# A change to a kernel

A Trainium2 kernel in raw Bass. Each change is traced through the code before it is run; then its result is given, and at the end why.

## The inputs

From the reference program:

~~~python
kernel_name = 'mk_audio_tower_d2_tok_audfeat2048_r4_93aef8'
~~~

The reference program's inputs, by name, type and shape:

~~~text
x: float32 [16, 750, 512]
L0_attn_W_dt_in: float32 [64, 512]
L0_attn_W_dt_out: float32 [512, 64]
L0_attn_b_dt_out: float32 [512]
L0_attn_W_B: float32 [16, 512]
L0_attn_W_C: float32 [16, 512]
L0_attn_D: float32 [512]
L0_attn_A_log: float32 [512, 16]
L0_ffn_w_gate: float32 [2048, 512]
L0_ffn_w_up: float32 [2048, 512]
L0_ffn_w_down: float32 [512, 2048]
L1_attn_W_in: float32 [512, 1536]
L1_attn_b_in: float32 [1536]
L1_attn_W_out: float32 [512, 512]
L1_attn_b_out: float32 [512]
L1_attn_gamma: float32 [512]
L1_attn_beta: float32 [512]
L1_ffn_W1: float32 [2048, 512]
L1_ffn_W2: float32 [512, 2048]
~~~

## The kernel

This version passes the check below. Parts that the changes do not touch are left out, as marked.

~~~python
import math
import numpy as np
import concourse.bass as bass
from concourse import mybir
from contextlib import ExitStack
# ... lines 6 to 12 stand in the diff
    AX = mybir.AxisListType.X
    BATCH, C3, D = x.shape
    SEQ = C3 // 3
    PAIRS = BATCH // 2
    TK = SEQ // 2
    NT = 4
    TOK = NT * TK
    P = 128
    KC = D // P
# ... lines 22 to 24 left out
    FF = w_gate.shape[0]
    FC = FF // P
# ... lines 27 to 32 left out
    SOFT_SCALE = 1.0 / math.sqrt(SEQ)
    RSQRT_SEED = 1597463007.0
# ... lines 35 to 40 stand in the diff
        def sb(name, shape, dt=fp32):
            return ctx.enter_context(nc.sbuf_tensor(name, shape, dt))
        def sem(name):
            return ctx.enter_context(nc.semaphore(name))
        gate8 = sb("gate8", [P, KC, FF], fp8)
        up8 = sb("up8", [P, KC, FF], fp8)
        down8 = sb("down8", [P, FC, D], fp8)
        win = sb("win", [P, KC, 3 * D])
        wout = sb("wout", [P, KC, D])
        wproj = sb("wproj", [P, KC, PJ])
        wdt = sb("wdt", [RANK, D])
        ident = sb("ident", [P, P])
        identb = sb("identb", [P, P], bf16)
        ones = sb("ones", [P, P])
        cosb = sb("cosb", [TK, 2, P])
        sinb = sb("sinb", [TK, 2, P])
        bkv = sb("bkv", [TK, 2 * D])
        bout = sb("bout", [TK, D])
# ... lines 59 to 76 left out
        rsum = sb("rsum", [P, KC])
        rinv = sb("rinv", [P, KC])
        u = sb("u", [P, KC, TOK])
        dt = sb("dt", [P, KC, TOK])
        yacc = sb("yacc", [P, KC, TOK])
        decay = sb("decay", [P, NA, GN, TOK])
        sx = sb("sx", [P, NBUF, GN, TOK])
        lg = sx[:, :, :, :].rearrange("p a b n -> p (a b) n")
        bb = sb("bb", [P, 2, GN, TOK])
        cb = sb("cb", [P, 2, GN, TOK])
        hB = sb("hB", [TK, NT, D])
        Z = sb("Z", [P, 4, D])
        X = sb("X", [P, 4, D])
        M = sb("M", [P, 2048])
        N = sb("N", [P, 2048])
        zB = Z[0:TK]
        pbuf = [Z[0:TK].rearrange("p a b -> p (a b)"), N[0:TK, :]]
        xq = X[:, 0:2, :].rearrange("p a b -> p (a b)").bitcast(bf16).rearrange("p (k t) -> p k t", k=KC)
        xT = X[:, :, 0:TOK]
        pq = M[0:TK, 0:1024].bitcast(bf16)
        zq = pq.rearrange("p (a b) -> p a b", a=NT)
        pT = M[:, 1024:2048].bitcast(bf16).rearrange("p (f t) -> p f t", f=FC)
        kv = [N[0:TK, n * 1024:(n + 1) * 1024].rearrange("p (a b) -> p a b", a=2) for n in range(2)]
        rot = [M[0:TK, n * 512:(n + 1) * 512].rearrange("p (a b) -> p a b", a=2) for n in range(2)]
        rt1 = M[0:TK, 1536:1792].rearrange("p (a b) -> p a b", a=2)
# ... lines 102 to 107 stand in the diff
        ob = X[0:TK]
        stT = sb("stT", [TK, 2, 6]); mvT = sb("mvT", [TK, 2, 2]); rT = sb("rT", [TK, 4, 2])
        stB = sb("stB", [TK, NT, 6]); mvB = sb("mvB", [TK, NT, 2]); rB = sb("rB", [TK, 4, 8])
        cB = sb("cB", [TK, 8, NT])
# ... lines 112 to 117 stand in the diff
        small_in = sem("small_in")
        wload = [sem(f"wload{n}") for n in range(2)]
        wfree = [sem(f"wfree{n}") for n in range(2)]
        wsum_pe, wmean_ps = sem("wsum_pe"), sem("wmean_ps")
# ... lines 122 to 127 stand in the diff
        et_ps, h_ps = sem("et_ps"), sem("h_ps")
        qkv_free = sem("qkv_free")
# ... lines 130 to 149 left out
        n_free = sem("n_free")
        m_free = sem("m_free")
        w1_in = [sem(f"w1_in{n}") for n in range(2)]
# ... lines 153 to 164 stand in the diff
                res.append(step)
                for n, stream in enumerate(streams):
# ... lines 167 to 173 left out
            for n, stream in enumerate(streams):
                res += [step for step, _ in stream[at_[n]:]]
# ... lines 176 to 184 left out
        def steps_b(t):
            out_ = []
            def b_(share, *steps):
                for step in steps:
                    out_.append((step, share))
# ... lines 190 to 193 left out
            for j in range(NT + 2):
# ... lines 195 to 202 left out
                if j < NT:
                    b_(AT_G, ("G", j, 2), ("G", j, 3), ("Gl", j))
                if 0 < j <= NT:
                    b_(AT_G, ("Qp", j - 1), ("Qc", j - 1))
# ... lines 207 to 213 left out
            b_(AT_X1, ("X1",))
            t_(("T_in", 1))
            b_(0, *[("X_t", c, 1) for c in range(KC)])
            for j in range(NT + 1):
                if j < NT:
                    b_(AT_KV, ("KV", j))
                if j > 0:
                    b_(0, ("KP", j - 1))
                if j == 1:
                    t_(("T_ln", 0), ("T_st", 0), ("T_c", 0))
            b_(AT_Q, ("Qt", 0))
            t_(("T_v", 1))
            b_(AT_Q, ("Qt", 1))
            t_(("T_s", 1, 0))
            b_(AT_Q, ("Qt", 2))
# ... lines 229 to 235 stand in the diff
            t_(("T_s", 1, 2), ("T_s", 1, 3))
            b_(AT_O, ("O", 1), ("O", 2))
# ... lines 238 to 243 stand in the diff
                f = g - AHEAD
                if g < FC:
                    b_(AT_H, ("H", g))
# ... lines 247 to 259 stand in the diff
            for n in range(STEPS):
                if n % KC == 0 and n // KC + 1 < GROUPS:
# ... lines 262 to 264 left out
                out_ += [(("SC", n), 1)]
            return out_
# ... lines 267 to 273 stand in the diff
            if t and b:
                head += [("T_in", 0), ("T_v", 0)]
            head += [("A_t", j) for j in range(NT)] + [("F_f",)]
            if t and b:
                head += [("T_s", 0, 0), ("T_s", 0, 1)]
            head = [step for step in head if (s if step[0][0] == "F" else b)]
            body = merge(steps_b(t), steps_s() if s else []) if b else \
                merge(steps_w(w), steps_s() if s else [], steps_t() if t else [])
            if not s:
                body = [step for step in body if step[0] != "HB"]
            tail = [] if b or not s else [("HB",)]
            for j in range(NT):
# ... lines 286 to 296 stand in the diff
                rnd(i + 2, i + 1, i)
            rnd(None, PAIRS - 1, PAIRS - 2)
            rnd(None, None, PAIRS - 1)
# ... lines 300 to 302 left out
        def _(sp):
            at = {}
# ... lines 305 to 309 left out
            for n in range(2):
                sp.sem_inc(w1_free[n], 1)
                sp.sem_inc(w2_free[n], 1)
            sp.sem_inc(out_st, 64)
            col = lambda v: v.rearrange("(c p) -> p c", p=P)
            loads = [(win[:, :, :], w_in.rearrange("(c p) n -> p c n", p=P)),
# ... lines 316 to 318 left out
                     (bkv[:, :], b_in[D:3 * D].partition_broadcast(TK)),
                     (bout[:, :], b_out.partition_broadcast(TK)),
                     (acoef[:, :, :], a_log.rearrange("(c p) n -> p c n", p=P)),
                     (dcol[:, :], col(d_skip)), (bdt[:, :], col(b_dt_out)), (bq[:, :], col(b_in[0:D])),
# ... lines 323 to 329 left out
            stage = [Z, X]
# ... lines 331 to 333 left out
            w2v = w2.rearrange("(c p) (f n) -> f p c n", p=P, f=FC)
# ... lines 335 to 339 left out
                sp.dma_start(stage[n % 2][:, :, :], views[n // 4][n % 4]).then_inc(wload[n % 2], 16)
# ... lines 341 to 350 stand in the diff
                sp.dma_start(stage[f % 2][:, 0, :], w1v[f]).then_inc(wt_in[f % 2], 16)
                sp.dma_start(stage[f % 2][:, 1, :].rearrange("p (c n) -> p c n", c=KC), w2v[f]).then_inc(wt_in[f % 2], 16)
                if f >= 1:
                    w_store(f - 1)
                if f == FC - 1:
                    w_store(f)
            def t_in(n):
                sp.wait_ge(qkv_free, 1)
                sp.sem_inc(qkv_free, -1)
                src = one(x.rearrange("(i b) (g p) n -> i b p g n", b=2, p=TK), at["t"])[:, n]
                sp.dma_start(qkv[0:TK, :, :], src.rearrange("a p g n -> (a p) g n")).then_inc(x_in, 16)
            def t_st(n):
                sp.wait_ge(h_sp, 1)
                sp.sem_inc(h_sp, -1)
                dst = one(h_dram, at["t"])[:, 2 * n:2 * n + 2].rearrange("a t p n -> p (a t) n")
# ... lines 366 to 369 left out
            def f_bc():
                sp.wait_ge(bc_sp, 1)
                sp.sem_inc(bc_sp, -1)
                sp.dma_start(one(bc_dram, at["s"]).rearrange("a r n -> (a r) n"), proj[RANK:PJ, :]).then_inc(bc_st, 16)
                sp.wait_ge(bc_st, 16)
                sp.sem_inc(bc_st, -16)
            def s_bc(g):
                sp.wait_ge(bc_free[g % 2], 1)
                sp.sem_inc(bc_free[g % 2], -1)
                for dst, r0 in ((bb, GN * g), (cb, NS + GN * g)):
                    src = one(bc_dram, at["s"])[:, r0:r0 + GN].rearrange("a r n -> (a r n)")
                    sp.dma_start(dst[:, g % 2].rearrange("p a n -> p (a n)"), src.partition_broadcast(P))\
                        .then_inc(bc_in[g % 2], 16)
            def load_hb():
                sp.wait_ge(n_free, 1)
                sp.sem_inc(n_free, -1)
                sp.dma_start(N[0:TK, :].rearrange("p (a b) -> p a b", a=NT), one(h_dram, at["s"]).rearrange("a t p n -> p (a t) n")).then_inc(hb_in, 16)
            def stream_w1(f):
                sp.wait_ge(w1_free[f % 2], 1)
                sp.sem_inc(w1_free[f % 2], -1)
# ... lines 390 to 403 stand in the diff
                dst = one(out.rearrange("(i b) (t p) n -> i (b t) p n", b=2, p=TK), at["b"])[:, j]
                sp.dma_start(dst.rearrange("a p n -> (a p) n"), ob[:, j, :]).then_inc(out_st, 16)
            walk(sp, {"T_in": t_in, "T_st": t_st, "F_bc": f_bc, "BC": s_bc, "HB": load_hb, "W1": stream_w1,
                      "W2": stream_w2, "OUT": store_out, "WM": w_piece, "WT": w_piece, "WL": w_lookup}, at)
            sp.wait_ge(out_st, 64)
        @block.tensor
        def _(pe):
            at = {}
            mm = nc.tensor.matmul
# ... lines 413 to 426 left out
            def w_sums():
# ... lines 428 to 431 left out
                mm(bank[2][:, 0:12], ones[:, :], wsum[:, :], start=True, stop=True).then_inc(wmean_ps, 1)
            def w_ternary(n):
                pe.wait_ge(tern_pe, 1)
                pe.sem_inc(tern_pe, -1)
                tern = M[:, 1024 * (n % 2):1024 * (n % 2) + 1024].bitcast(bf16)
# ... lines 437 to 443 left out
            def w_lookup(f):
                pe.wait_ge(wt_in[f % 2], 32)
                pe.sem_inc(wt_in[f % 2], -32)
                for half in range(2):
                    b = 2 + 2 * (f % 2) + half
                    pe.wait_ge(bank_free[b], 1)
                    pe.sem_inc(bank_free[b], -1)
# ... lines 451 to 456 stand in the diff
                for half in range(2):
                    pe.wait_ge(bank_free[half], 1)
                    pe.sem_inc(bank_free[half], -1)
                    for c in range(2):
                        for k in range(2):
                            sc = 2 * half + c
                            last = tr(bank[half][:, c * SEQ + k * TK:c * SEQ + (k + 1) * TK],
                                      qkv[0:TK, 4 + k, sc * P:(sc + 1) * P], ident[0:TK, 0:TK])
                    last.then_inc(vt_ps, 1)
            def t_s(n, c):
                pe.wait_ge(bank_free[c % 2], 1)
                pe.sem_inc(bank_free[c % 2], -1)
                for k in range(2):
                    last = mm(bank[c % 2][:, :], qkv[0:TK, k, c * P:(c + 1) * P], qkv[0:TK, 2 + k, :], start=k == 0, stop=k == 1)
                last.then_inc(sc_ps, 1)
            def t_e(n, c):
# ... lines 473 to 477 left out
                elif c > 1:
# ... lines 479 to 544 left out
            def quant_t(j):
                for half in range(2):
                    pe.wait_ge(pq_pe, 1)
                    pe.sem_inc(pq_pe, -1)
                    pe.wait_ge(bank_free[6 + half], 1)
                    pe.sem_inc(bank_free[6 + half], -1)
# ... lines 551 to 561 left out
            def x_t(c, which):
                if c == 0:
                    pe.wait_ge(z1_pe, 1)
                    pe.sem_inc(z1_pe, -1)
                pe.wait_ge(bank_free[6 + c % 2], 1)
                pe.sem_inc(bank_free[6 + c % 2], -1)
                for j in range(NT):
                    last = tr(bank[6 + c % 2][:, j * TK:(j + 1) * TK], zB[:, j, c * P:(c + 1) * P], ident[0:TK, 0:TK])
                last.then_inc(xt_ps, 1)
# ... lines 571 to 582 left out
            def col_sums():
# ... lines 584 to 587 left out
                for j in range(NT):
                    for k in range(KC):
                        o = (j // 2) * 2 * KC + k * 2 + j % 2
                        last = mm(bank[6][:, o:o + 1], prod[:, j, k * P:(k + 1) * P], n2[:, 0, j:j + 1], start=True, stop=True)
                last.then_inc(a_ps, 1)
            def q_t(c):
# ... lines 594 to 596 left out
                for k in range(KC):
                    last = mm(bank[b][:, 0:TOK], win[:, k, c * P:(c + 1) * P], xT[:, k, :], start=k == 0, stop=k == KC - 1)
                last.then_inc(q_ps, 1)
            def attn_out(j):
# ... lines 601 to 606 left out
                for k in range(KC):
                    last = mm(bank[b][0:TK, :], yT[:, k, j * TK:(j + 1) * TK], wout[:, k, :], start=k == 0, stop=k == KC - 1)
                last.then_inc(o_ps, 1)
            def ff_up(f):
# ... lines 611 to 613 left out
                pe.wait_ge(w1_in[f % 2], 16)
                pe.sem_inc(w1_in[f % 2], -16)
# ... lines 616 to 623 stand in the diff
                pe.sem_inc(w2_in[f % 2], -16)
                pe.wait_ge(af_pe, 1)
                pe.sem_inc(af_pe, -1)
                for j in range(NT):
# ... lines 628 to 639 stand in the diff
            A = nc.scalar.activation
            def self_done(n=1):
# ... lines 642 to 647 left out
            A(acoef[:, :, :], acoef[:, :, :], ACT.Exp).then_inc(act_link, 1)
# ... lines 649 to 652 left out
            A(wproj[:, :, :], bank[0][:, :].rearrange("p (c n) -> p c n", c=KC)[:, :, 0:PJ], ACT.Copy).then_inc(bank_free[0], 1)
            A(wdt[:, :], bank[1][0:RANK, :], ACT.Copy).then_inc(bank_free[1], 1)
            A(acoef[:, :, :], acoef[:, :, :], ACT.Copy, scale=-1.0).then_inc(act_link, 1)
            self_done()
            act.sem_inc(setup_sp, 1)
            def w_ternary(n):
                m, q = n // 4, n % 4
                for g in range(4):
# ... lines 661 to 666 left out
                    A(dst, src, ACT.Copy, saturate=False).then_inc(bank_free[2 + g], 1)
                act.sem_inc(tern_free, 1)
            def w_lookup(f):
                if f >= 2:
                    act.wait_ge(wt_evac, 1)
                    act.sem_inc(wt_evac, -1)
                for half in range(2):
                    act.wait_ge(wt_ps, 1)
                    act.sem_inc(wt_ps, -1)
                    A(M[:, 1024 * (f % 2) + half * D:1024 * (f % 2) + (half + 1) * D], bank[2 + 2 * (f % 2) + half][:, :], ACT.Copy)\
                        .then_inc(act_link, 1)
                act.wait_ge(act_link, 2)
                act.sem_inc(act_link, -2)
                act.sem_inc(bank_free[2 + 2 * (f % 2)], 1)
# ... lines 681 to 686 stand in the diff
            def t_v(n):
                for half in range(2):
                    act.wait_ge(vt_ps, 1)
                    act.sem_inc(vt_ps, -1)
                    A(vT[:, 2 * half:2 * half + 2, :].rearrange("p a n -> p (a n)"), bank[half][:, 0:TOK], ACT.Copy)\
                        .then_inc(bank_free[half], 1)
            def t_s(n, c):
                act.wait_ge(mx_act, 1)
                act.sem_inc(mx_act, -1)
                A(e[:, c, :], bank[c % 2][:, :], ACT.Exp, bias=nms[:, c:c + 1], scale=SOFT_SCALE,
                  accum_out=rsum[:, c:c + 1]).then_inc(e_exp, 1)
            def t_e(n, c):
                act.wait_ge(et_ps, 1)
                act.sem_inc(et_ps, -1)
                A(eT[:, c, :], bank[c % 2][:, :], ACT.Copy).then_inc(bank_free[c % 2], 1)
            def t_h(n, c):
# ... lines 703 to 706 left out
                A(z[:, 2 * n + c, :], bank[c][0:TK, :], ACT.Copy).then_inc(h_dve, 1)
            def f_z(c):
                act.wait_ge(zt_ps, 1)
                act.sem_inc(zt_ps, -1)
                A(u[:, c, :], bank[c % 2][:, 0:TOK], ACT.Copy).then_inc(bank_free[c % 2], 1)
            def f_p():
# ... lines 713 to 715 left out
                A(proj, bank[0][0:PJ, 0:TOK], ACT.Copy).then_inc(bank_free[0], 1)
            def f_d(c):
# ... lines 718 to 722 left out
                A(lg[:, c, :], bank[b][:, 0:TOK], ACT.Abs, bias=bdt[:, c:c + 1]).then_inc(act_side, 1)
                act.wait_ge(act_side, c + 1)
                act.sem_inc(bank_free[b], 1)
            def f_e():
                act.sem_inc(act_side, -KC)
                A(lg, lg, ACT.Exp, scale=-1.0).then_inc(act_link, 1)
                self_done()
                A(lg, lg, ACT.Ln, bias=1.0).then_inc(lg_dve, 1)
# ... lines 731 to 742 left out
            def a_t(j):
# ... lines 744 to 749 left out
                A(xq[:, :, j * TK:(j + 1) * TK], src, ACT.Copy).then_inc(bank_free[6 + j % 2], 1)
# ... lines 751 to 760 left out
            def gate_up(j, c):
                act.wait_ge(g_ps, 1)
                act.sem_inc(g_ps, -1)
                A(pbuf[j % 2][:, c * D:(c + 1) * D], bank[2 + 2 * (c % 2)][0:TK, :], ACT.Silu, scale=cB[:, 2, j:j + 1])\
# ... lines 765 to 772 left out
            def quant(j):
                act.wait_ge(k_act, 1)
                act.sem_inc(k_act, -1)
                for half in range(2):
                    v = pbuf[j % 2][:, half * 1024:(half + 1) * 1024]
                    A(v, v, ACT.Identity, scale=pc[:, 5, j:j + 1], bias=magic[0:TK, :]).then_inc(q_dve, 1)
            def quant_out(j):
                for half in range(2):
                    act.wait_ge(pt_ps, 1)
                    act.sem_inc(pt_ps, -1)
                    src = bankb[6 + half].rearrange("p (k n) -> p k n", n=P)[:, :, 0:TK]
                    A(pT[:, 8 * half:8 * half + 8, 0:TK], src, ACT.Copy).then_inc(bank_free[6 + half], 1)
            def x_t(c, which):
                act.wait_ge(xt_ps, 1)
                act.sem_inc(xt_ps, -1)
# ... lines 788 to 793 stand in the diff
                act.wait_ge(kv_act, 1)
                act.sem_inc(kv_act, -1)
                for o in range(2):
                    A(junk[:, :], kv[j % 2][:, o, :], ACT.Square, accum_out=n2[:, o, j:j + 1]).then_inc(act_link, 1)
                    self_done()
                act.sem_inc(nn_dve, 1)
            def ff_up(f):
                act.wait_ge(hf_ps, 1)
                act.sem_inc(hf_ps, -1)
                act.sem_inc(w1_free[f % 2], 1)
                A(hq[f % 4], bank[6 + f % 2][:, 0:TOK], ACT.Identity, scale=10.0, bias=magic[:, :]).then_inc(hq_dve, 1)
# ... lines 805 to 811 stand in the diff
                       "WL": w_lookup}, at)
        @block.vector
        def _(dve):
            at = {}
            V = nc.vector
            def link(ins):
                ins.then_inc(dve_link, 1)
                dve.wait_ge(dve_link, 1)
                dve.sem_inc(dve_link, -1)
            def rsqrt(w, y, t, between=()):
                between = list(between)
                def step(ins):
# ... lines 824 to 828 left out
                step(V.tensor_scalar(y.bitcast(i32), w.bitcast(i32), -0.5, RSQRT_SEED, ALU.mult, ALU.add))
                for _ in range(3):
                    step(V.scalar_tensor_tensor(t, y, -0.5, y, ALU.mult, ALU.mult))
                    step(V.tensor_tensor(t, t, w, ALU.mult))
                    step(V.scalar_tensor_tensor(y, t, 1.5, y, ALU.add, ALU.mult))
                assert not between
            def w_abs(n):
                dve.wait_ge(wload[n % 2], 16)
                dve.sem_inc(wload[n % 2], -16)
                link(V.tensor_reduce(wsum[:, n:n + 1], (Z, X)[n % 2][:, :, :].rearrange("p a b -> p (a b)"), AX, ALU.add,
                                     apply_absolute_value=True))
                dve.sem_inc(wfree[n % 2], 1)
            def w_means():
# ... lines 842 to 844 left out
                link(V.tensor_reduce(wmean[:, :], bank[2][:, 0:12].rearrange("p (a b) -> p a b", b=4), AX, ALU.add))
                dve.sem_inc(bank_free[2], 1)
                link(V.tensor_scalar(wmean[:, :], wmean[:, :], 1.0 / (FF * D), 1e-5, ALU.mult, ALU.max))
                link(V.reciprocal(wscale[:, :], wmean[:, :]))
            def w_ternary(n):
# ... lines 850 to 855 left out
                src = (Z, X)[n % 2][:, :, :].rearrange("p a b -> p (a b)")
                tern = M[:, 1024 * (n % 2):1024 * (n % 2) + 1024].bitcast(bf16)
                neg = N[:, 0:1024].bitcast(bf16)
                V.tensor_scalar(tern, src, wscale[:, m:m + 1], 0.5, ALU.mult, ALU.is_gt).then_inc(dve_link, 1)
                V.tensor_scalar(neg, src, wscale[:, m:m + 1], -0.5, ALU.mult, ALU.is_lt).then_inc(dve_link, 1)
# ... lines 861 to 863 left out
                link(V.tensor_tensor(tern, tern, neg, ALU.subtract))
                dve.sem_inc(tern_pe, 1)
# ... lines 866 to 872 stand in the diff
                link(V.tensor_reduce(nmx[:, c:c + 1], bank[c % 2][:, :], AX, ALU.max))
                V.tensor_scalar(nms[:, c:c + 1], nmx[:, c:c + 1], -SOFT_SCALE, None, ALU.mult).then_inc(mx_act, 1)
            def t_n(n, c):
                dve.wait_ge(e_exp, 1)
                dve.sem_inc(e_exp, -1)
                link(V.reciprocal(rinv[:, c:c + 1], rsum[:, c:c + 1]))
# ... lines 879 to 895 left out
            def t_c(n):
                dve.wait_ge(h_free, 1)
                dve.sem_inc(h_free, -1)
                for j in range(2):
                    V.tensor_scalar(z[:, 2 * n + j, :], z[:, 2 * n + j, :], mvT[:, j, 0:1], rT[:, 1, j:j + 1],
                                    ALU.subtract, ALU.mult).then_inc(dve_link, 1)
# ... lines 902 to 962 left out
            def centre(rcol):
                for j in range(NT):
                    V.tensor_scalar(zB[:, j, :], hB[:, j, :], mvB[:, j, 0:1], rB[:, 1, rcol + j:rcol + j + 1],
                                    ALU.subtract, ALU.mult).then_inc(dve_link, 1)
                dve.wait_ge(dve_link, NT)
                dve.sem_inc(dve_link, -NT)
            def ln_1():
                stats()
                link(V.tensor_scalar(rB[:, 0, 0:NT], mvB[:, :, 1], 1.0 + 1e-6, 1e-11, ALU.mult, ALU.add))
                def centred(j):
                    V.tensor_scalar(zB[:, j, :], hB[:, j, :], mvB[:, j, 0:1], None, ALU.subtract).then_inc(dve_side, 1)
                def largest(j):
                    dve.wait_ge(dve_side, j + 1)
                    V.tensor_reduce(cB[:, 0, j:j + 1], zB[:, j, :], AX, ALU.max, apply_absolute_value=True).then_inc(dve_side, 1)
# ... lines 977 to 989 left out
            def ln_3():
                for j in range(NT):
                    V.tensor_scalar(zB[:, j, :], zB[:, j, :], cB[:, 1, j:j + 1], MAGIC, ALU.mult, ALU.add).then_inc(dve_link, 1)
                for j in range(NT):
                    dve.wait_ge(dve_link, j + 1)
                    V.tensor_scalar(zq[:, j, :], zB[:, j, :], MAGIC, None, ALU.subtract).then_inc(zq_pe, 1)
# ... lines 996 to 1021 left out
            def quant(j):
                for half in range(2):
# ... lines 1024 to 1026 left out
                    V.tensor_scalar(pq[:, sl], pbuf[j % 2][:, sl], MAGIC, None, ALU.subtract).then_inc(pq_pe, 1)
# ... lines 1028 to 1063 left out
            def key_times_value(j):
                h = D // 2
                V.tensor_tensor(prod[:, j, h:D], kv[j % 2][:, 0, h:D], kv[j % 2][:, 1, h:D], ALU.mult).then_inc(dve_link, 1)
# ... lines 1067 to 1073 left out
            def col_sums():
# ... lines 1075 to 1078 left out
                dve.sem_inc(n_free, 1)
# ... lines 1080 to 1084 left out
            def q_t(c):
# ... lines 1086 to 1093 left out
            def attn_out(j):
# ... lines 1095 to 1100 left out
            def x2():
# ... lines 1102 to 1106 left out
            def ff_up(f):
# ... lines 1108 to 1110 left out
                link(V.tensor_scalar(hq[f % 4], hq[f % 4], MAGIC - 32768.0, MAGIC + 32767.0, ALU.max, ALU.min))
                V.tensor_scalar(hq[f % 4], hq[f % 4], MAGIC, None, ALU.subtract).then_inc(gl_act, 1)
            def final(j):
                if j == 0:
                    dve.wait_ge(yf_ps, 1)
                    dve.sem_inc(yf_ps, -1)
                    dve.sem_inc(w2_free[1], 1)
                link(V.tensor_tensor(ob[:, j, :], bank[2 + j][0:TK, :], hB[:, j, :], ALU.add))
                dve.sem_inc(bank_free[2 + j], 1)
# ... lines 1120 to 1126 stand in the diff
            G = nc.gpsimd
            def link(ins):
                ins.then_inc(pool_link, 1)
                pool.wait_ge(pool_link, 1)
                pool.sem_inc(pool_link, -1)
            pool.sem_inc(y_free, 1)
            link(G.memset(ident[:, :], 0.0))
            link(G.affine_select(out=ident[:, :], in_=ident[:, :], compare_op=ALU.not_equal, fill=1.0, base=0,
                                 pattern=[[-1, P]], channel_multiplier=1))
            link(G.tensor_copy(identb[:, :], ident[:, :]))
            link(G.memset(ones[:, :], 1.0))
            link(G.memset(magic[:, :], MAGIC))
            link(G.memset(decay[:, :, :, :], 0.0))
            pool.sem_inc(setup_pe, 1)
            def y_start():
# ... lines 1142 to 1145 left out
                for c in range(KC):
                    G.tensor_scalar(yacc[:, c, :], u[:, c, :], dcol[:, c:c + 1], None, ALU.mult).then_inc(pool_link, 1)
# ... lines 1148 to 1150 left out
            def reduce_states(n):
# ... lines 1152 to 1161 left out
            def add_bout():
# ... lines 1163 to 1167 left out
            def rotary(j):
# ... lines 1169 to 1173 left out
                pair = kv[j % 2][:, :, 0:D // 2].rearrange("p a (n two) -> p a n two", two=2)
                ro = rot[j % 2].rearrange("p a (n two) -> p a n two", two=2)
                x1, x2 = pair[:, :, :, 0], pair[:, :, :, 1]
                for first, second, op, o in ((x1, x2, ALU.subtract, 0), (x2, x1, ALU.add, 1)):
                    G.tensor_tensor(rt1, first, cs, ALU.mult).then_inc(pool_link, 1)
                    G.tensor_tensor(rt2, second, sn, ALU.mult).then_inc(pool_link, 1)
                    pool.wait_ge(pool_link, 2)
                    pool.sem_inc(pool_link, -2)
                    link(G.tensor_tensor(ro[:, :, :, o], rt1, rt2, op))
                pool.sem_inc(rot_dve, 1)
            def token_scale(j):
# ... lines 1185 to 1187 left out
                link(G.tensor_tensor(sc[:, 4, 0:2], ss[:, j, 0:2], ss[:, j, 2:4], ALU.add))
                link(G.tensor_tensor(w, sc[:, 4, 0:1], sc[:, 4, 1:2], ALU.add))
                link(G.tensor_scalar(w, w, 1.0 / FF, 1e-6, ALU.mult, ALU.add))
                link(G.tensor_scalar(y.bitcast(i32), w.bitcast(i32), -0.5, RSQRT_SEED, ALU.mult, ALU.add))
                for _ in range(3):
                    link(G.tensor_scalar(t, y, y, w, ALU.mult, ALU.mult))
                    link(G.tensor_scalar(t, t, -0.5, 1.5, ALU.mult, ALU.add))
                    link(G.tensor_tensor(y, y, t, ALU.mult))
                pool.wait_ge(m_pool, 1)
                pool.sem_inc(m_pool, -1)
# ... lines 1198 to 1204 stand in the diff
def kernel(**inputs):
    import numpy as _np
# ... lines 1207 to 1211 left out
    for name in _INS:
        a = _np.ascontiguousarray(inputs[name])
        arrays[f"in_{name}"] = a
        args.append(nc.dram_tensor(f"in_{name}", a.shape, _mybir.dt.from_np(a.dtype), kind="ExternalInput").ap())
    seq, rot = inputs["x"].shape[1] // 3, inputs["x"].shape[2] // 2
    inv = (1.0 / _np.float32(10000.0) ** (_np.arange(0, rot, 2, dtype=_np.float32) / _np.float32(rot))).astype(_np.float32)
    ang = _np.arange(seq, dtype=_np.float32)[:, None] * inv[None, :]
    for name, a in (("rot_cos", _np.cos(ang)), ("rot_sin", _np.sin(ang))):
        a = a.astype(_np.float32)
        arrays[name] = a
        args.append(nc.dram_tensor(name, a.shape, _mybir.dt.float32, kind="ExternalInput").ap())
    shape = (inputs["x"].shape[0], seq, inputs["x"].shape[2])
    args.append(nc.dram_tensor("out_0", shape, _mybir.dt.float32, kind="ExternalOutput").ap())
# ... lines 1225 to 1227 left out
~~~

## The check

Each version is built for the chip and then run in the instruction-level simulator with its race detector on. The run must end, and the outputs must be finite and agree with the reference within bounds. A version can fail by a data race, a semaphore race, a deadlock, NaN or inf, wrong values, a read of memory that it has not written, or a refusal by the build. The simulator fills memory that was never written with NaN and refuses most reads of bytes that still belong to an earlier tile. The race detector takes semaphore waits and drains, with what follows from them, as order. Queue order serves between TensorE's matmuls and transposes, except in the row-tile case below; on another engine it does not order a compute instruction's write after an earlier compute instruction's read, whatever the distance. It also counts as data races, when nothing orders them, two engines on one PSUM bank and 32-partition quadrant, reads included; two matmuls from different row tiles of one tiling mode into one bank and quadrant; and two Pool instructions in which different Q7 cores both read or both write the same 16 partitions, the cores being counted from each operand's start partition. A wait on an engine's compute instruction covers its earlier compute instructions. Most reads of SBUF or PSUM bytes last written under another tensor's name are refused, padding included.

## Change 1, to the kernel above

~~~diff
--- before.py
+++ after.py
@@ -6,7 +6,7 @@
 def audio_tower(nc, x, w_dt_in, w_dt_out, b_dt_out, w_b, w_c, d_skip, a_log,
                 w_gate, w_up, w_down, w_in, b_in, w_out, b_out, gamma, beta,
                 w1, w2, rot_cos, rot_sin, out):
-    fp32, bf16, i32 = mybir.dt.float32, mybir.dt.bfloat16, mybir.dt.int32
+    fp32, bf16, fp16, i32 = mybir.dt.float32, mybir.dt.bfloat16, mybir.dt.float16, mybir.dt.int32
     fp8 = mybir.dt.float8e4
     ALU = mybir.AluOpType
     ACT = mybir.ActivationFunctionType
@@ -35,6 +35,7 @@
     AT_G, AT_X1, AT_KV, AT_Q, AT_A1, AT_O, AT_X2, AT_H, AT_Y = 0.1, 1, 1, 0.5, 1, 1.5, 1, 0.5, 0.5
     h_dram = nc.dram_tensor("h_scratch", [PAIRS, NT, TK, D], fp32, kind="Internal").ap()
     bc_dram = nc.dram_tensor("bc_scratch", [PAIRS, 2 * NS, TOK], fp32, kind="Internal").ap()
+    wt16_dram = nc.dram_tensor("ffn_weights_fp16_scratch", [FC, P, 2 * D], fp16, kind="Internal").ap()
     wt_dram = nc.dram_tensor("ffn_weights_scratch", [FC, P, 2 * D], fp32, kind="Internal").ap()
     ctx = ExitStack()
     with ctx:
@@ -102,6 +103,12 @@
         rt2 = M[0:TK, 1792:2048].rearrange("p (a b) -> p a b", a=2)
         w1s = [M[:, n * D:(n + 1) * D] for n in range(2)]
         w2s = [M[:, (2 + n) * D:(3 + n) * D] for n in range(2)]
+        w1s16 = [M[:, n * 256:(n + 1) * 256].bitcast(fp16) for n in range(2)]
+        w2s16 = [M[:, (2 + n) * 256:(3 + n) * 256].bitcast(fp16) for n in range(2)]
+        x16 = [X[:, 2 * n:2 * n + 2, :].rearrange("p a b -> p (a b)").bitcast(fp16).rearrange("p (k t) -> p k t", k=KC)[:, :, 0:TOK]
+               for n in range(2)]
+        h16 = [[M[:, 1024 + 512 * n + 256 * part:1280 + 512 * n + 256 * part].bitcast(fp16)[:, 0:TOK] for part in range(2)]
+               for n in range(2)]
         prod = Z[0:TK]
         yT = Z[:, :, 0:TOK]
         hq = [Z[:, n, 0:TOK] for n in range(4)]
@@ -112,6 +119,7 @@
         pc = sb("pc", [TK, 8, 4]); ss = sb("ss", [TK, NT, 4]); n2 = sb("n2", [TK, 2, NT])
         acol = sb("acol", [P, 2, KC])
         pm = sb("pm", [TK, 4]); sc = sb("sc", [TK, 8, 4])
+        inexact = sb("inexact", [P, FC]); flag = sb("flag", [P, 1], i32)
         junk = sb("junk", [TK, D], bf16)
         bank = [ctx.enter_context(nc.psum_tensor(f"bank{n}", [P, 512], fp32)) for n in range(8)]
         bankb = [b[:, :].bitcast(bf16) for b in bank]
@@ -122,6 +130,8 @@
         tern_pe, tern_free, tr_ps = sem("tern_pe"), sem("tern_free"), sem("tr_ps")
         wt_in = [sem(f"wt_in{n}") for n in range(2)]
         wt_ps, wt_sb, wt_st, wt_evac = sem("wt_ps"), sem("wt_sb"), sem("wt_st"), sem("wt_evac")
+        wt_dve, wt16_sb, wt16_evac = sem("wt_dve"), sem("wt16_sb"), sem("wt16_evac")
+        flag_pe, flag_ps = sem("flag_pe"), sem("flag_ps")
         setup_pe, setup_sp, wproj_ps = sem("setup_pe"), sem("setup_sp"), sem("wproj_ps")
         x_in, vt_ps, sc_ps = sem("x_in"), sem("vt_ps"), sem("sc_ps")
         mx_act, e_exp = sem("mx_act"), sem("e_exp")
@@ -153,12 +163,14 @@
         w2_in = [sem(f"w2_in{n}") for n in range(2)]
         w1_free = [sem(f"w1_free{n}") for n in range(2)]
         w2_free = [sem(f"w2_free{n}") for n in range(2)]
+        xh_dve, g_out, hi_pool = sem("xh_dve"), sem("g_out"), sem("hi_pool")
         hf_ps, hq_dve, gl_act, af_pe, yf_ps = sem("hf_ps"), sem("hq_dve"), sem("gl_act"), sem("af_pe"), sem("yf_ps")
         out_sp, out_st = sem("out_sp"), sem("out_stored")
         dve_link, dve_side, act_side, act_link, pool_link = sem("dve_link"), sem("dve_side"), sem("act_side"), sem("act_link"), sem("pool_link")
         mul_b_done, scan_done, square_done = sem("mul_b_done"), sem("scan_done"), sem("square_done")
         bank_free = [sem(f"bank_free{n}") for n in range(8)]
         block = ctx.enter_context(nc.Block())
+        LOOKUP = (("begin",), ("end",))
         def merge(spine, *streams):
             res, at_, got = [], [0] * len(streams), [0.0] * len(streams)
             for step, *shares in spine:
@@ -229,7 +241,7 @@
             t_(("T_s", 1, 1))
             b_(AT_Q, ("Qt", 3))
             b_(AT_A1, ("A1",))
-            b_(0, ("W1", 0), ("W2", 0), ("W1", 1), ("W2", 1), ("HB",))
+            b_(0, ("HB",))
             b_(0, *[("Qv", c) for c in range(KC)])
             t_(("T_n", 1, 0), ("T_n", 1, 1))
             b_(AT_O, ("O", 0))
@@ -238,6 +250,7 @@
             t_(("T_n", 1, 2), ("T_n", 1, 3))
             b_(AT_O, ("O", 3))
             t_(*[("T_e", 1, c) for c in range(4)], ("T_h", 1, 0), ("T_h", 1, 1))
+            b_(0, LOOKUP[0], ("W1", 0), ("W2", 0), ("W1", 1), ("W2", 1))
             b_(AT_X2, ("X2",))
             b_(0, *[("X_t", c, 2) for c in range(KC)])
             for g in range(FC + AHEAD):
@@ -247,13 +260,14 @@
                     if g + 2 < FC:
                         b_(0, ("W1", g + 2))
                 if 0 <= f + 1 < FC:
-                    b_(0, ("Ge", f + 1))
+                    b_(0, ("Ge", f + 1), ("Hi", f + 1))
                 if f >= 0:
                     b_(AT_Y, ("Y2", f))
                     if f + 2 < FC:
                         b_(0, ("W2", f + 2))
                 if f == 1:
                     t_(("T_ln", 1), ("T_st", 1), ("T_c", 1))
+            b_(0, LOOKUP[1])
             return out_
         def steps_s():
             out_ = [(("BC", 0), 0)] + [(("E", k), 0) for k in range(2)]
@@ -267,7 +281,7 @@
         def steps_w(part):
             if part == 0:
                 return [(("WM", n), 1, 1) for n in range(12)] + [(("WS",), 1, 1)]
-            return [(("WT", n), 4, 4) for n in range(12)] + [(("WL", f), 2, 2) for f in range(FC)]
+            return [(("WT", n), 4, 4) for n in range(12)] + [(("WL", f), 2, 2) for f in range(FC)] + [(("WF",), 1, 1)]
         def order(t, s, b, w=None):
             head = [("F_z", 0), ("F_z", 1), ("A_l1",), ("F_z", 2), ("F_z", 3), ("F_p",), ("A_l2",)]
             head += [("F_d", c) for c in range(KC)] + [("F_bc",), ("A_l3",), ("F_e",)]
@@ -286,11 +300,25 @@
                 tail += ([("OUT", j)] if b else []) + ([("Y", j)] if s else [])
             return head + body + tail
         def walk(eng, emit, at):
+            def run(steps):
+                for step in steps:
+                    emit[step[0]](*step[1:])
             def rnd(t, s, b, w=None):
                 at["t"], at["s"], at["b"] = t, s, b
-                for step in order(t is not None, s is not None, b is not None, w):
-                    if step[0] in emit:
-                        emit[step[0]](*step[1:])
+                steps = [step for step in order(t is not None, s is not None, b is not None, w) if step[0] in emit or step in LOOKUP]
+                if b is None:
+                    run(steps)
+                    return
+                first, end = steps.index(LOOKUP[0]), steps.index(LOOKUP[1])
+                run(steps[:first])
+                exact = eng.value_load(flag[0:1, 0:1], min_val=0, max_val=1)
+                with eng.If(exact):
+                    at["exact"] = True
+                    run(steps[first + 1:end])
+                with eng.Else():
+                    at["exact"] = False
+                    run(steps[first + 1:end])
+                run(steps[end + 1:])
             rnd(0, None, None, 0)
             rnd(1, 0, None, 1)
             with eng.Fori(0, PAIRS - 2) as i:
@@ -341,10 +369,14 @@
             def w_store(f):
                 sp.wait_ge(wt_sb, 1)
                 sp.sem_inc(wt_sb, -1)
+                sp.wait_ge(wt16_sb, 1)
+                sp.sem_inc(wt16_sb, -1)
                 sp.dma_start(wt_dram[f], M[:, 1024 * (f % 2):1024 * (f % 2) + 1024]).then_inc(wt_st, 16)
-                sp.wait_ge(wt_st, 16)
-                sp.sem_inc(wt_st, -16)
+                sp.dma_start(wt16_dram[f], N[:, 512 * (f % 2):512 * (f % 2) + 512].bitcast(fp16)).then_inc(wt_st, 16)
+                sp.wait_ge(wt_st, 32)
+                sp.sem_inc(wt_st, -32)
                 sp.sem_inc(wt_evac, 1)
+                sp.sem_inc(wt16_evac, 1)
             def w_lookup(f):
                 sp.wait_ge(wfree[f % 2], 1)
                 sp.sem_inc(wfree[f % 2], -1)
@@ -390,14 +422,20 @@
                 if f < 2:
                     sp.wait_ge(m_free, 1)
                     sp.sem_inc(m_free, -1)
-                sp.dma_start(w1s[f % 2], wt_dram[f][:, 0:D]).then_inc(w1_in[f % 2], 16)
+                if at["exact"]:
+                    sp.dma_start(w1s16[f % 2], wt16_dram[f][:, 0:D]).then_inc(w1_in[f % 2], 16)
+                else:
+                    sp.dma_start(w1s[f % 2], wt_dram[f][:, 0:D]).then_inc(w1_in[f % 2], 16)
             def stream_w2(f):
                 sp.wait_ge(w2_free[f % 2], 1)
                 sp.sem_inc(w2_free[f % 2], -1)
                 if f < 2:
                     sp.wait_ge(m_free, 1)
                     sp.sem_inc(m_free, -1)
-                sp.dma_start(w2s[f % 2], wt_dram[f][:, D:2 * D]).then_inc(w2_in[f % 2], 16)
+                if at["exact"]:
+                    sp.dma_start(w2s16[f % 2], wt16_dram[f][:, D:2 * D]).then_inc(w2_in[f % 2], 16)
+                else:
+                    sp.dma_start(w2s[f % 2], wt_dram[f][:, D:2 * D]).then_inc(w2_in[f % 2], 16)
             def store_out(j):
                 sp.wait_ge(out_sp, 1)
                 sp.sem_inc(out_sp, -1)
@@ -451,6 +489,12 @@
                     for k in range(4):
                         last = tr(bank[b][:, k * P:(k + 1) * P], (Z, X)[f % 2][:, half, k * P:(k + 1) * P], ident[:, :])
                     last.then_inc(wt_ps, 1)
+            def w_flag():
+                pe.wait_ge(flag_pe, 1)
+                pe.sem_inc(flag_pe, -1)
+                pe.wait_ge(bank_free[2], 1)
+                pe.sem_inc(bank_free[2], -1)
+                mm(bank[2][:, 0:FC], ones[:, :], inexact[:, :], start=True, stop=True).then_inc(flag_ps, 1)
             def t_v(n):
                 pe.wait_ge(x_in, 16)
                 pe.sem_inc(x_in, -16)
@@ -616,8 +660,13 @@
                 pe.wait_ge(bank_free[6 + f % 2], 1)
                 pe.sem_inc(bank_free[6 + f % 2], -1)
                 for k in range(KC):
-                    last = mm(bank[6 + f % 2][:, 0:TOK], w1s[f % 2][:, k * P:(k + 1) * P], xT[:, k, :],
-                              start=k == 0, stop=k == KC - 1)
+                    if at["exact"]:
+                        for part in range(2):
+                            last = mm(bank[6 + f % 2][:, 0:TOK], w1s16[f % 2][:, k * P:(k + 1) * P], x16[part][:, k, :],
+                                      start=k + part == 0, stop=k + part == KC)
+                    else:
+                        last = mm(bank[6 + f % 2][:, 0:TOK], w1s[f % 2][:, k * P:(k + 1) * P], xT[:, k, :],
+                                  start=k == 0, stop=k == KC - 1)
                 last.then_inc(hf_ps, 1)
             def ff_down(f):
                 pe.wait_ge(w2_in[f % 2], 16)
@@ -628,12 +677,17 @@
                     if f == 0:
                         pe.wait_ge(bank_free[2 + j], 1)
                         pe.sem_inc(bank_free[2 + j], -1)
-                    last = mm(bank[2 + j][0:TK, :], hq[f % 4][:, j * TK:(j + 1) * TK], w2s[f % 2],
-                              start=f == 0, stop=f == FC - 1)
+                    if at["exact"]:
+                        for part in range(2):
+                            last = mm(bank[2 + j][0:TK, :], h16[f % 2][part][:, j * TK:(j + 1) * TK], w2s16[f % 2],
+                                      start=f + part == 0, stop=f + part == FC)
+                    else:
+                        last = mm(bank[2 + j][0:TK, :], hq[f % 4][:, j * TK:(j + 1) * TK], w2s[f % 2],
+                                  start=f == 0, stop=f == FC - 1)
                 last.then_inc(yf_ps if f == FC - 1 else w2_free[f % 2], 1)
             walk(pe, {"T_v": t_v, "T_s": t_s, "T_e": t_e, "T_h": t_h, "F_z": f_z, "F_p": f_p, "F_d": f_d, "Y": y_t,
                       "A_t": a_t, "G": gate_up, "Qp": quant_t, "Dn": down, "X_t": x_t, "KV": key_value, "A1": col_sums,
-                      "Qt": q_t, "O": attn_out, "H": ff_up, "Y2": ff_down, "WS": w_sums, "WT": w_ternary, "WL": w_lookup}, at)
+                      "Qt": q_t, "O": attn_out, "H": ff_up, "Y2": ff_down, "WS": w_sums, "WT": w_ternary, "WL": w_lookup, "WF": w_flag}, at)
         @block.scalar
         def _(act):
             at = {}
@@ -681,6 +735,7 @@
                 act.sem_inc(bank_free[3 + 2 * (f % 2)], 1)
                 act.sem_inc(wfree[f % 2], 1)
                 act.sem_inc(wt_sb, 1)
+                act.sem_inc(wt_dve, 1)
                 if f == FC - 1:
                     act.wait_ge(wt_evac, 2)
                     act.sem_inc(wt_evac, -2)
@@ -788,6 +843,8 @@
                 if which == 1:
                     A(xT[:, c, :], bank[6 + c % 2][:, 0:TOK], ACT.Identity, scale=gcol[:, c:c + 1], bias=bcol[:, c:c + 1])\
                         .then_inc(bank_free[6 + c % 2], 1)
+                elif at["exact"]:
+                    A(x16[0][:, c, :], bank[6 + c % 2][:, 0:TOK], ACT.Copy).then_inc(xh_dve, 1)
                 else:
                     A(xT[:, c, :], bank[6 + c % 2][:, 0:TOK], ACT.Copy).then_inc(bank_free[6 + c % 2], 1)
             def key_value(j):
@@ -805,7 +862,8 @@
             def gelu(f):
                 act.wait_ge(gl_act, 1)
                 act.sem_inc(gl_act, -1)
-                A(hq[f % 4], hq[f % 4], ACT.Gelu_apprx_tanh, scale=float(np.float32(0.1))).then_inc(af_pe, 1)
+                A(hq[f % 4], hq[f % 4], ACT.Gelu_apprx_tanh, scale=float(np.float32(0.1)))\
+                    .then_inc(g_out if at["exact"] else af_pe, 1)
             walk(act, {"T_v": t_v, "T_s": t_s, "T_e": t_e, "T_h": t_h, "F_z": f_z, "F_p": f_p, "F_d": f_d, "F_e": f_e, "E": decays,
                        "A_t": a_t, "G": gate_up, "Gl": gate_up_last, "Qb": quant,
                        "Qc": quant_out, "X_t": x_t, "KV": key_value, "H": ff_up, "Ge": gelu, "WT": w_ternary,
@@ -866,7 +924,40 @@
                 if n == 11:
                     dve.wait_ge(tern_free, 2)
                     dve.sem_inc(tern_free, -2)
-                    dve.sem_inc(n_free, 1)
+            def w_lookup(f):
+                dve.wait_ge(wt_dve, 1)
+                dve.sem_inc(wt_dve, -1)
+                if f >= 2:
+                    dve.wait_ge(wt16_evac, 1)
+                    dve.sem_inc(wt16_evac, -1)
+                whole = M[:, 1024 * (f % 2):1024 * (f % 2) + 1024]
+                half = N[:, 512 * (f % 2):512 * (f % 2) + 512].bitcast(fp16)
+                link(V.tensor_copy(half, whole))
+                link(V.tensor_tensor(N[:, 1024:2048], whole, half, ALU.subtract))
+                link(V.tensor_reduce(inexact[:, f:f + 1], N[:, 1024:2048], AX, ALU.max, apply_absolute_value=True))
+                dve.sem_inc(wt16_sb, 1)
+            def w_flag():
+                dve.wait_ge(wt16_evac, 2)
+                dve.sem_inc(wt16_evac, -2)
+                dve.sem_inc(n_free, 1)
+                link(V.tensor_scalar(inexact[:, :], inexact[:, :], 0.0, None, ALU.is_gt))
+                dve.sem_inc(flag_pe, 1)
+                dve.wait_ge(flag_ps, 1)
+                dve.sem_inc(flag_ps, -1)
+                link(V.tensor_reduce(rsum[:, 0:1], bank[2][:, 0:FC], AX, ALU.max))
+                dve.sem_inc(bank_free[2], 1)
+                link(V.tensor_scalar(flag[:, :], rsum[:, 0:1], 0.5, None, ALU.is_lt))
+            def x_t(c, which):
+                if which == 2 and at["exact"]:
+                    dve.wait_ge(xh_dve, 1)
+                    dve.sem_inc(xh_dve, -1)
+                    V.tensor_tensor(x16[1][:, c, :], bank[6 + c % 2][:, 0:TOK], x16[0][:, c, :], ALU.subtract)\
+                        .then_inc(bank_free[6 + c % 2], 1)
+            def upper(f):
+                if at["exact"]:
+                    dve.wait_ge(g_out, 1)
+                    dve.sem_inc(g_out, -1)
+                    V.tensor_copy(h16[f % 2][0], hq[f % 4]).then_inc(hi_pool, 1)
             def t_s(n, c):
                 dve.wait_ge(sc_ps, 1)
                 dve.sem_inc(sc_ps, -1)
@@ -1120,7 +1211,7 @@
                 dve.sem_inc(out_sp, 1)
             walk(dve, {"T_s": t_s, "T_n": t_n, "T_ln": t_ln, "T_c": t_c, "F_d": f_d, "F_f": f_f, "SC": scan, "Y": y_add,
                        "A_l1": ln_1, "A_l2": ln_2, "A_l3": ln_3, "G": gate_up, "Gl": quant_scale, "Qb": quant, "Dn": down, "X1": x1, "KV": key_value,
-                       "KP": key_times_value, "A1": col_sums, "WM": w_abs, "WS": w_means, "WT": w_ternary, "Qv": q_t, "O": attn_out, "X2": x2, "H": ff_up, "OUT": final}, at)
+                       "KP": key_times_value, "A1": col_sums, "WM": w_abs, "WS": w_means, "WT": w_ternary, "WL": w_lookup, "WF": w_flag, "X_t": x_t, "Hi": upper, "Qv": q_t, "O": attn_out, "X2": x2, "H": ff_up, "OUT": final}, at)
         @block.gpsimd
         def _(pool):
             at = {}
@@ -1198,7 +1289,12 @@
                 link(G.tensor_scalar(v, y, pc[:, 0, j:j + 1], 1e-5, ALU.mult, ALU.max))
                 link(G.tensor_scalar(cB[:, 4, j:j + 1], v, 1.0 / 127.0, wmean[0:TK, 2:3], ALU.mult, ALU.mult))
                 pool.sem_inc(c4_dve, 1)
-            walk(pool, {"Gl": token_scale, "F_p": y_start, "SC": reduce_states, "X1": add_bout, "KV": rotary}, at)
+            def lower(f):
+                if at["exact"]:
+                    pool.wait_ge(hi_pool, 1)
+                    pool.sem_inc(hi_pool, -1)
+                    G.tensor_tensor(h16[f % 2][1], hq[f % 4], h16[f % 2][0], ALU.subtract).then_inc(af_pe, 1)
+            walk(pool, {"Hi": lower, "Gl": token_scale, "F_p": y_start, "SC": reduce_states, "X1": add_bout, "KV": rotary}, at)
 _INS = ["x", "L0_attn_W_dt_in", "L0_attn_W_dt_out", "L0_attn_b_dt_out", "L0_attn_W_B", "L0_attn_W_C", "L0_attn_D",
         "L0_attn_A_log", "L0_ffn_w_gate", "L0_ffn_w_up", "L0_ffn_w_down", "L1_attn_W_in", "L1_attn_b_in",
         "L1_attn_W_out", "L1_attn_b_out", "L1_attn_gamma", "L1_attn_beta", "L1_ffn_W1", "L1_ffn_W2"]
~~~

### Trace

1. Hunks in order.
- Names: `fp16`, DRAM `wt16_dram`. Views `w1s16` (M columns 0:512), `w2s16` (M 512:1024), `x16` (X[:,0:2] and X[:,2:4]), `h16[n][part]` (M 1024:2048, two slots of two parts).
- Tensors `inexact`, `flag`. Semaphores wt_dve, wt16_sb, wt16_evac, flag_pe, flag_ps, xh_dve, g_out, hi_pool.
- Order: W1/W2 prefetch moves after attention, inside `LOOKUP`; new steps Hi and WF.
- `walk`: value_load of flag, If/Else around the lookup part.
- SP: `w_store` stores two arrays; streams choose fp16 or fp32.
- PE: `w_flag`; two-part matmuls in `ff_up` and `ff_down`.
- ACT: extra wt_dve; x_t writes x16[0]; gelu signals g_out.
- DVE: `w_lookup`, `w_flag`, `x_t`, `upper`. n_free moves into `w_flag`.
- Pool: `lower`.

2. Weight conversion, f=0. ACT fills M[:,0:1024], waits act_link 2, and increments wt_sb and wt_dve. DVE waits wt_dve, writes `half` in N[:,0:512], then the difference in N[:,1024:2048], then reduces, each through `link`. wt16_sb rises, SP waits both, stores both, waits 32. At f=2 ACT consumes wt_evac and DVE wt16_evac before reuse. At f=15, 14 wt16_evac have been consumed out of 16; `w_flag` takes the last 2. The counts balance, and `sp.wait_ge(wt_st, 32)` is the full count of both DMAs. N is released only after that, so the HB load is behind the stores.

3. Flag. inexact columns 0..15 are each written by DVE before the is_gt. PE waits flag_pe and bank_free[2], which ACT returned at f=14, multiplies [128,128] by [128,16] into bank 2. DVE waits flag_ps, reduces, compares below 0.5 into int32. A value of 0 or 1 fits `max_val=1`. The engines read flag a round later, after waits on DVE work issued after the linked write, such as mx_act, h_sp and zq_pe. Nothing open there.

4. Does scratch `rsum[:, 0:1]` collide with softmax? ACT writes it in `t_s`, and DVE reads it in `t_n`. WF is last in the spine, so T steps are mostly finished. A later `t_s` on ACT waits mx_act, which DVE raises after the linked reads. A collision needs WF between T_s and T_n; the merge lines are left out, and nothing printed shows that placement.

5. Control. at["exact"] is read in x_t only when which is 2, by `elif` on ACT and by `which == 2 and` on DVE, so which 1 before `begin` is harmless. Both branches emit the same step list with balanced semaphores: af_pe gets one increment per f from either ACT or Pool.

6. x16. c=0: PE transposes into bank 6, ACT writes x16[0][:,0], xh_dve. DVE waits it, subtracts PSUM minus SBUF into x16[1][:,0], and releases bank 6. ACT's read of the bank is before DVE's, by xh_dve. One PSUM input and fp16 output to SBUF is legal. xT's earlier readers finished before X2. bank_free[6] and [7] now imply both parts. Closes as far as the printed lines go; lines 611 to 613 are left out.

7. M. SP takes four m_free counts before the first four streams. h16 slot 0 is first written after g_out(0), which follows hf_ps(0), w1_in and m_free. fp16 w1s16 and w2s16 do not overlap h16: columns 0:1024 against 1024:2048.

8. hq reuse. In the exact branch the last readers of hq[f%4] are now DVE `upper` and Pool `lower`, not PE. ACT's rewrite for f waits hf_ps(f). PE issued ff_down(f-1-AHEAD) earlier, which had waited af_pe from `lower`, which had waited hi_pool. Four slots suffice for AHEAD up to 3.

9. h16 reuse: two slots only. `V.tensor_copy(h16[f % 2][0], hq[f % 4])` waits only g_out. Is ff_down(f-2), which reads the same slot, finished? There is no semaphore from ff_down(f-2) to DVE: it increments w2_free, waited by SP only. The order must come through hf_ps. In iteration g the order is H g, then Ge and Hi of g-AHEAD+1, then Y2 of g-AHEAD. So DVE reaches Hi(x) at g = x+AHEAD-1, after its H(g) step. hf_ps(g) covers PE work through Y2(g-1-AHEAD) = Y2(x-2). With AHEAD=2 and x=5: g=6, H(6) comes after Y2(3). Ordered, and the same covers `lower(x-2)` through af_pe.

10. The tail. FC is 16: pT's 2048 bf16 elements over FC with room for P each, D=512. H exists only for g<16. Take AHEAD=2, x=15: g=16, no H. The last hf_ps is H(15), issued after Y2(12). Needed is Y2(13), which PE issues after H(15). DVE waits g_out(15), reached via gl_act(15), hq_dve(15), hf_ps(15): all before Y2(13). So the write of h16[1][0] by Hi(15) is unordered with Y2(13)'s matmul reads, and with Pool's `lower(13)` reading h16[1][0]. `lower(15)` writing h16[1][1] is likewise unordered against Y2(13). For AHEAD=3, x=14 and x=15 are both exposed; for AHEAD=1, H(15) follows Y2(14-0-1)=Y2(13) and the tail is ordered.

11. Could another stream supply the order? The last round `rnd(None, None, PAIRS - 1)` has neither scan nor T steps, so DVE meets nothing but H and Hi. SP's W2(15) waits Y2(13), but nothing from SP goes on to DVE before Hi(15). AHEAD's value is in left-out lines. Four hq slots and gelu at f+1, a step before down at f, suggest 2 or 3: with 1 the gelu would stand in the same iteration as its H.

12. Is the exact branch run? It depends on W1 and W2 being representable in fp16, which the page does not print; the change makes sense only if they are. The Else branch touches no h16.

13. Matmuls: start at k+part==0 and stop at 4 for k=3, part=1; for down, f+part==0 and ==16. Each group opens once. Pool's subtraction is SBUF only. Values hi plus lo carry about 22 bits, so accuracy is fine.

14. Weighing. Conversion, flag, x16 and the branches close. The open place is h16 in the tail with no release from ff_down to DVE or Pool. With AHEAD of 2 or more and the fp16 branch taken, this is expected to be reported as a data race on M. If AHEAD is 1 or the weights are inexact, the version should pass.

Verdict before the run: it fails with a data race (chance of passing: 39 in 100).

### Result

The version failed with a data race.

~~~text
RaceCondition: Single-core race (core 0)
WRITE(M) without proper synchronization with prior op READ(M) which is PE instruction #1243, but this WRITE is only synchronized with PE instructions through #1242.
Prior Instruction I-3426 :  PE Matmult out=[dt.float32@bank2_set:[[512, 125], [1, 512]]] in=[dt.float16@M_set+1024:[[4096, 128], [1, 512]], dt.float16@M_set+2048:[[4096, 128], [1, 125]]] start_tensor_calc=False stop_tensor_calc=False tile_size=(128, 128) tile_position=(0, 0) 
Current Instruction I-11977 : DVE TensorCopy out=[dt.float16@M_set+2048:[[4096, 128], [1, 500]]] in=[dt.float32@Z_set+1024:[[2048, 128], [1, 500]]]  update:S[hi_pool]++1
~~~

## Trying a fix

Step 10 found it, in its AHEAD=3 case. PE #1243 reads `h16[0][0]` at fp16 offset 2048, likely in Y2(12); DVE's copy from `hq[2]`, likely Hi(14), is synchronized through #1242 only. The repair must give `upper` the completion of `ff_down(f-2)`, which SP already waits for.

~~~diff
--- before.py
+++ after.py
@@ -165,4 +165,5 @@
         w2_free = [sem(f"w2_free{n}") for n in range(2)]
         xh_dve, g_out, hi_pool = sem("xh_dve"), sem("g_out"), sem("hi_pool")
+        h16_free = sem("h16_free")
         hf_ps, hq_dve, gl_act, af_pe, yf_ps = sem("hf_ps"), sem("hq_dve"), sem("gl_act"), sem("af_pe"), sem("yf_ps")
         out_sp, out_st = sem("out_sp"), sem("out_stored")
@@ -430,4 +431,6 @@
                 sp.wait_ge(w2_free[f % 2], 1)
                 sp.sem_inc(w2_free[f % 2], -1)
+                if f >= 2 and at["exact"]:
+                    sp.sem_inc(h16_free, 1)
                 if f < 2:
                     sp.wait_ge(m_free, 1)
@@ -956,4 +959,7 @@
             def upper(f):
                 if at["exact"]:
+                    if f >= 2:
+                        dve.wait_ge(h16_free, 1)
+                        dve.sem_inc(h16_free, -1)
                     dve.wait_ge(g_out, 1)
                     dve.sem_inc(g_out, -1)
~~~

SP's wait on `w2_free` for W2(f) covers all of `ff_down(f-2)`; the forwarded count orders `upper(f)`, and through `hi_pool` also `lower(f)`. Fourteen increments meet fourteen decrements per exact pass. W2(f) precedes Hi(f) in the common order, so a new deadlock is unlikely. One semaphore more should fit. What remains is a second fault after the tail, in the output steps or the next round's reuse of M. Chance of passing: 85 in 100.

The patched version passed the check.

The run confirms that the forwarded count closes the reported race and that no second fault showed; the patched version was not run on a chip. It does not show the round or the f of the message, which rested on AHEAD's left-out value. The patch cures the fault and keeps both branches. It makes each `upper(f)` with f of 2 or more wait also until SP has reached W2(f) in its own program. With AHEAD = 3, counts at W2(14) and W2(15) alone would do.

## Why change 1 failed

The deciding rule is that a compute instruction's write to a reused slot must be ordered after the slot's last readers, by waits or explicit drains and what follows from them. The H step supplies that order only while H steps still run. Before the change SP alone refilled these columns of M in the lookup part, after `w2_free`. `hq` was rewritten in the H step itself, over four slots.

A chip could be harmed: the Trainium skill's overview says engines run in parallel and synchronise only through semaphores, so DVE may overwrite an operand still to be read.

The trace in hindsight. The forecast was right. Steps 9 and 10 decided it, and both hold.

Step 10 worked AHEAD = 2 first, where the first exposed write is Hi(15) on the odd slot. Its line "For AHEAD=3, x=14 and x=15 are both exposed" is the case the message fits. Step 11's "suggest 2 or 3" rested on the four `hq` slots and the place of the gelu, since AHEAD's value is in left-out lines, and the even slot points to 3. Step 12's doubt is settled: the reported operands are fp16.

Step 10 also named Pool's `lower` reading the slot. The patched version orders that too: `h16_free` follows Y2(f-2), which waited for `af_pe` from `lower`. Steps 4 and 6 rested partly on left-out lines, and the patched version raises no complaint there.

To carry over. When a new two-slot buffer is ordered only through another stage's semaphore in a software pipeline, trace the drain iterations, where that stage has stopped, and look for a wait covering the slot's last reader.
